# A change to a kernel

A Trainium2 kernel in raw Bass. Each change is traced through the code before it is run; then its result is given, and at the end why.

## The inputs

From the reference program:

~~~python
kernel_name = 'mk_recurrent_d1_jaxref_r8_f726b4'
_drawn_inputs = setup_inputs
def setup_inputs(seed: int=0):
    np.random.seed(seed)
    _w = jnp.asarray
    def _L0_attn_setup():
        import jax, jax.numpy as jnp
        import numpy as np
        D_MODEL = 128
        NUM_HEADS = 16
        D_K = D_MODEL // NUM_HEADS
        B, S = (4, 256)
        key = jax.random.key(seed)
        k1, k2, k3 = jax.random.split(key, 3)
        x = jax.random.normal(k1, (B, S, D_MODEL), dtype=jnp.float32)
        w_qkv = jax.random.normal(k2, (3, NUM_HEADS, D_K, D_MODEL), dtype=jnp.float32) / np.sqrt(D_MODEL)
        w_o = jax.random.normal(k3, (D_MODEL, D_MODEL), dtype=jnp.float32) / np.sqrt(D_MODEL)
        return {'x': x, 'w_qkv': w_qkv, 'w_o': w_o}
    _L0_attn_in = _L0_attn_setup()
    def _L0_ffn_setup():
        import jax, jax.numpy as jnp
        import numpy as np
        JITTER_EPS = 0.01
        def phi_routing(logits, jitter_eps=JITTER_EPS):
            m, sel = jax.lax.top_k(logits, 2)
            T, E = logits.shape
            m1 = m[:, :1]
            factor1 = jnp.maximum(jnp.abs(logits), m1)
            mask1 = (m1 - logits) / factor1 > 2.0 * jitter_eps
            p1 = jax.nn.softmax(jnp.where(mask1, -jnp.inf, logits), axis=-1)
            mult1 = jnp.take_along_axis(p1, sel[:, :1], axis=-1)
            m2 = m[:, 1:2]
            factor2 = jnp.maximum(jnp.abs(logits), m2)
            mask2 = (m2 - logits) / factor2 > 2.0 * jitter_eps
            drop_top1 = jnp.arange(E)[None, :] == sel[:, :1]
            p2 = jax.nn.softmax(jnp.where(mask2 | drop_top1, -jnp.inf, logits), axis=-1)
            mult2 = jnp.take_along_axis(p2, sel[:, 1:2], axis=-1)
            return (jnp.concatenate([mult1, mult2], axis=-1), sel)
        key = jax.random.key(seed)
        k = jax.random.split(key, 5)
        B, S, H, F, E = (1, 64, 128, 512, 8)
        return {'hidden_states': jax.random.normal(k[0], (B, S, H), jnp.float32), 'gate_w': jax.random.normal(k[1], (E, H), jnp.float32) * 0.02, 'w1': jax.random.normal(k[2], (E, F, H), jnp.float32) * 0.02, 'w2': jax.random.normal(k[3], (E, H, F), jnp.float32) * 0.02, 'w3': jax.random.normal(k[4], (E, F, H), jnp.float32) * 0.02}
    _L0_ffn_in = _L0_ffn_setup()
    _d = {'L0_attn_x': _L0_attn_in['x'], 'L0_attn_w_qkv': _L0_attn_in['w_qkv'], 'L0_attn_w_o': _L0_attn_in['w_o'], 'L0_ffn_gate_w': _L0_ffn_in['gate_w'], 'L0_ffn_w1': _L0_ffn_in['w1'], 'L0_ffn_w2': _L0_ffn_in['w2'], 'L0_ffn_w3': _L0_ffn_in['w3']}
    _x0 = _d['L0_attn_x']
    _d['L0_attn_x'] = jax.random.normal(jax.random.fold_in(jax.random.key(seed), 1), (1, 2048, 128), dtype=_x0.dtype)
    del _x0
    return _d
def setup_inputs(seed=0):
    import zlib
    import numpy as np
    out = dict(_drawn_inputs(seed))
    spreads = {}
    factors = {'L0_attn_w_qkv': 8.0,
     'L0_attn_w_o': 8.0,
     'L0_ffn_gate_w': 8.0,
     'L0_ffn_w1': 8.0,
     'L0_ffn_w2': 8.0,
     'L0_ffn_w3': 8.0}
    for name, (base, spread) in spreads.items():
        noise = np.random.default_rng([zlib.crc32(name.encode()), seed]).standard_normal(out[name].shape)
        drawn = base * np.exp(spread * noise) if base else spread * noise
        out[name] = jnp.asarray(drawn.astype(out[name].dtype))
    for name, factor in factors.items():
        out[name] = (out[name] * factor).astype(out[name].dtype)
    return out
~~~

## The kernel

This version passes the check below. Parts that the changes do not touch are left out, as marked.

~~~python
from contextlib import ExitStack
import concourse.bass as bass
from concourse import mybir
F32 = mybir.dt.float32
BF16 = mybir.dt.bfloat16
U32 = mybir.dt.uint32
I32 = mybir.dt.int32
ALU = mybir.AluOpType
ACT = mybir.ActivationFunctionType
AX = mybir.AxisListType
P = 128
T = 2048
NT = T // P
D = 128
H = 16
DK = D // H
HG = 4
NG = H // HG
CW = 512
NC = T // CW
TC = CW // P
NPART = 3
SK = NPART * NPART * DK
SKM = SK + NPART
VW = 2 * DK
E = 8
F = 512
FC = F // P
MT = (2 * T + E * (P - 1)) // P
NEG = -3.0e38
EPS = 1e-5
JITTER2 = 2.0 * 0.01
SCALE = DK ** -0.5
UNITS = [(c, j) for c in range(NC) for j in range(TC * (c + 1))]
UNIT_AT = {u: q for q, u in enumerate(UNITS)}
NU = len(UNITS)
NPAIR = 2 * NU
def unit_columns(c, j):
    first = P * max(0, j - TC * c)
    return first, CW - first
def max_items():
    items, due = [], []
    for s in range(NC):
        for c in range(s + 1):
            for i in range(s * TC, (s + 1) * TC):
                for h in range(HG):
                    items.append(("block", i, c, h))
                    if due and len(items) >= due[0][0]:
                        items.append(("turn", due.pop(0)[1]))
        due.append((len(items) + 7, s))
    return items + [("turn", s) for _, s in due]
ITEMS = max_items()
NI = len(ITEMS)
TURN_AT = {it[1]: n for n, it in enumerate(ITEMS) if it[0] == "turn"}
LAST_BLOCK = {s: max(n for n, it in enumerate(ITEMS) if it[0] == "block" and it[1] // TC == s) for s in range(NC)}
LAST_OF_KEYS = {c: max(n for n, it in enumerate(ITEMS) if it[0] == "block" and it[2] == c) for c in range(NC)}
def block_width(i, c):
    return CW if c < i // TC else P * (i % TC + 1)
def item_cost(it):
    return block_width(it[1], it[2]) + 60 if it[0] == "block" else 60
def max_share():
    total_u = sum(unit_columns(*u)[1] + 60 for u in UNITS)
    total_i = sum(item_cost(it) for it in ITEMS)
    share, n, done_u, done_i = [], 0, 0, 0
    for u in UNITS:
        done_u += unit_columns(*u)[1] + 60
        n0 = n
        while n < NI and done_i < total_i * done_u / total_u / 0.93:
            done_i += item_cost(ITEMS[n])
            n += 1
        share.append((n0, n))
    return share
SHARE = max_share()
PROJECT_AT = {UNIT_AT[(c + 1, 0)] + 7: c for c in range(NC - 1)}
GATE_AT = NU - 5
def build(nc, x, wqkvT, woT, gateT, w1T, w3T, w2T, out):
    ctx = ExitStack()
    with ctx:
        def sb(name, shape, dt=F32):
            return ctx.enter_context(nc.sbuf_tensor(name, shape, dt))
        def sem(name):
            return ctx.enter_context(nc.semaphore(name))
        qparts = nc.dram_tensor("qparts", [NC, NPART, DK, H, CW], BF16, kind="Internal").ap()
        kparts = nc.dram_tensor("kparts", [NC, DK, NPART, H, CW], BF16, kind="Internal").ap()
        mparts = nc.dram_tensor("mparts", [NC, NPART, H, CW], BF16, kind="Internal").ap()
        attn_raw = nc.dram_tensor("attn_raw", [NG - 1, P, T], F32, kind="Internal").ap()
        slot_x = nc.dram_tensor("slot_x", [MT * P, D], F32, kind="Internal").ap()
        slot_y = nc.dram_tensor("slot_y", [MT * P, D], F32, kind="Internal").ap()
        psS = ctx.enter_context(nc.psum_tensor("psS", [P, 4, CW], F32))
        psM = ctx.enter_context(nc.psum_tensor("psM", [P, 3, CW], F32))
        psO = ctx.enter_context(nc.psum_tensor("psO", [P, CW], F32))
        X = sb("X", [P, NT, D])
        xn = sb("xn", [P, NT, D])
        xnT = sb("xnT", [P, T])
        wqkv_sb = sb("wqkv_sb", [P, 3 * D])
# ... lines 96 to 100 left out
        stats = sb("stats", [P, NT, 6])
        mv = sb("mv", [P, NT, 2])
        var_eps = sb("var_eps", [P, NT])
        minus_half = sb("minus_half", [P, TC])
        rstd = sb("rstd", [P, NT])
        ident = sb("ident", [P, P])
        identb = sb("identb", [P, P], BF16)
        behind = sb("behind", [P, P], BF16)
        before = sb("before", [P, P])
        ones = sb("ones", [P, P])
        causal = sb("causal", [P, CW])
        zeros = sb("zeros", [P, D])
        Vp = sb("Vp", [P, NT, H, VW])
        rest = sb("rest", [P, 2, CW])
        QA = sb("QA", [P, NC, HG, CW], BF16)
        KA = sb("KA", [P, NC, HG, CW], BF16)
        QB = sb("QB", [P, NC, HG, CW], BF16)
        KB = sb("KB", [P, NC, HG, CW], BF16)
        VA = sb("VA", [P, NT, HG, VW])
        probs = sb("probs", [P, 2, HG, CW])
        junk = sb("junk", [P, 3, CW], BF16)
        QP = QA[:, :, 0:NPART, :]
        KP = probs[:, :, :, :].rearrange("p b h n -> p (b h n)").bitcast(BF16)[:, 0:NC * NPART * CW].rearrange(
# ... lines 124 to 129 left out
        orow = xnT[:, :].rearrange("p (c n) -> p c n", c=NC)
# ... lines 131 to 135 left out
        xn_ok = sem("xn_ok")
        var_ok = sem("var_ok")
        rstd_ok = sem("rstd_ok")
# ... lines 139 to 157 left out
        m_mm = sem("m_mm")
# ... lines 159 to 167 left out
        o_row = sem("o_row")
        o_out = sem("o_out")
        route = Route(nc, sb, sem)
        ffn = Ffn(nc, sb, sem, probs[:, :, :, :].rearrange("p b h n -> p (b h) n"))
        fin = Final(nc, sem, QB, KB, Vp, orow)
        def group(g):
            return bass.ds(g * HG, HG)
        block = ctx.enter_context(nc.Block())
        @block.sync
        def _(sp):
            def load_k(dst, g, p, done):
                sp.dma_start(dst[0:SK, p, :, :].rearrange("r h n -> r (h n)"),
                             kparts[p, :, :, group(g), :].rearrange("k j h n -> (k j) (h n)").unsqueeze(0)
                             .to_broadcast([NPART, NPART * DK, HG * CW])).then_inc(done, 16)
            def load_q(dst, g, p, done):
                sp.dma_start(dst[0:SK, p, :, :].rearrange("r h n -> r (h n)"),
                             qparts[p, :, :, group(g), :].rearrange("i k h n -> (i k) (h n)").unsqueeze(1)
                             .to_broadcast([NPART * DK, NPART, HG * CW])).then_inc(done, 16)
            def load_m(g, p, done):
                sp.dma_start(QA[SK:SKM, p, :, :].rearrange("a h n -> a (h n)"),
                             mparts[p, :, group(g), :].rearrange("a h n -> a (h n)")).then_inc(done, 16)
            def store_m(g, s):
                sp.dma_start(mparts[s, :, group(g), :].rearrange("a h (i n) -> a (h i) n", n=P),
                             mturn[:, s, :]).then_inc(m_out, 16)
            def store_o(g, c):
                sp.dma_start(attn_raw[bass.ds(g, 1), :, c * CW:(c + 1) * CW].rearrange("a p n -> (a p) n"),
                             orow[:, c, :]).then_inc(o_out, 16)
            sp.sem_inc(o_out, 1)
            for k in range(NC):
                sp.dma_start(X[:, TC * k:TC * (k + 1), :],
                             x[k * CW:(k + 1) * CW, :].rearrange("(i p) d -> p i d", p=P)).then_inc(x_in[k], 16)
            for k in range(NC):
                sp.wait_ge(p3_ok, 2 * k + 1)
                for j in range(NPART):
                    sp.dma_start(kparts[k, :, j, :, :], KP[:, k, j, :]
                                 ).then_inc(parts_out[k], 16)
                sp.wait_ge(p3_ok, 2 * k + 2)
                sp.dma_start(qparts[k].rearrange("i k h n -> (k h) i n"), QP[:, k, :, :]).then_inc(parts_out[k], 16)
                sp.wait_ge(parts_out[k], 64)
                load_k(KB, 0, k, kb_in[k])
                load_q(QB, 0, k, qb_in[k])
            sp.wait_ge(route.zeroed, 1)
            sp.dma_start(slot_x.rearrange("(i p) d -> p i d", p=P),
                         zeros[:, :].unsqueeze(1).to_broadcast([P, MT, D])).then_inc(route.filled, 16)
            sp.wait_ge(kset, 1)
            for p in range(NC):
                load_k(KA, 0, p, ka_in[p])
                load_q(QA, 0, p, qa_in[p])
            for s in range(NC):
                sp.wait_ge(m_red, TURN_AT[s] + 1)
                store_m(0, s)
                sp.wait_ge(m_mm, LAST_BLOCK[s] + 1)
                load_q(QB, 1, s, qb_in[s])
                sp.wait_ge(m_out, 16 * (s + 1))
                load_m(0, s, qa_in[s])
            for p in range(NC):
                load_k(KB, 1, p, kb_in[p])
            with sp.Fori(0, NG - 1) as g:
                nxt = (g + 2) % NG
                for c in range(NC):
                    if c == NC - 1:
                        for p in range(NC - 1):
                            q = UNIT_AT[(c, TC * p + TC - 1)]
                            sp.wait_ge(s_mm, NPAIR * g + 2 * q + 2)
                            load_k(KA, g + 1, p, ka_in[p])
                            sp.wait_ge(m_mm, NI * (g + 1) + LAST_OF_KEYS[p] + 1)
                            load_k(KB, nxt, p, kb_in[p])
                    sp.wait_ge(m_red, NI * (g + 1) + TURN_AT[c] + 1)
                    store_m(g + 1, c)
                    load_q(QB, nxt, c, qb_in[c])
# ... lines 238 to 245 left out
                    load_m(g + 1, c, qa_in[c])
                    sp.wait_ge(o_row, NC * g + c + 2)
                    store_o(g, c)
            ffn.sp(sp, slot_x, slot_y, route)
            sp.wait_ge(o_out, 16 * (NG - 1) * NC + 1)
            sp.wait_ge(va_in, NG * NC)
            fin.sp(sp, attn_raw, out, o_row, NC * (NG - 1) + 1)
        @block.gpsimd
        def _(pool):
            nc.gpsimd.memset(ident[:, :], 0.0).then_inc(cst, 1)
            nc.gpsimd.memset(ones[:, :], 1.0).then_inc(cst, 1)
            nc.gpsimd.memset(causal[:, :], 0.0).then_inc(cst, 1)
            nc.gpsimd.memset(zeros[:, :], 0.0).then_inc(route.zeroed, 1)
            nc.gpsimd.memset(minus_half[:, :], -0.5).then_inc(cst, 1)
            pool.wait_ge(cst, 4)
# ... lines 261 to 272 left out
            for k in range(NC):
                pool.wait_ge(var_ok, k + 1)
                nc.gpsimd.tensor_tensor(rstd[:, TC * k:TC * k + TC], var_eps[:, TC * k:TC * k + TC],
                                        minus_half[:, 0:TC], ALU.pow).then_inc(rstd_ok, 1)
            route.pool_constants(pool)
            nc.gpsimd.memset(Vp[:, :, :, :], 1.0).then_inc(v_set, 1)
# ... lines 279 to 281 left out
            for n in range(2 * NC):
                dst = (KP, QP)[n % 2]
                pool.wait_ge(p2_ok, n + 1)
                nc.gpsimd.tensor_tensor(dst[:, n // 2, 2, :], rest[:, n % 2, :], dst[:, n // 2, 1, :],
                                        ALU.subtract).then_inc(p3_ok, 1)
            def place_v(g, p):
                nc.gpsimd.tensor_copy(VA[:, p * TC:(p + 1) * TC, :, :],
                                      Vp[:, p * TC:(p + 1) * TC, group(g), :]).then_inc(va_in, 1)
            def cut_maxima(gm, s):
                wait_apart(pool, m_full, gm * NC + s + 1, l_passed)
                nc.gpsimd.tensor_copy(msplit[:, s, 0, :], mfull[:, s, :]).then_inc(m_chain, 1)
                pool.wait_ge(m_chain, gm * (3 * NC) + 3 * s + 1)
                nc.gpsimd.tensor_tensor(mrest[:, s, :], mfull[:, s, :], msplit[:, s, 0, :],
                                        ALU.subtract).then_inc(m_chain, 1)
                wait_apart(pool, m_chain, gm * (3 * NC) + 3 * s + 2, l_passed)
                nc.gpsimd.tensor_copy(msplit[:, s, 1, :], mrest[:, s, :]).then_inc(m_chain, 1)
                pool.wait_ge(m_chain, gm * (3 * NC) + 3 * s + 3)
                nc.gpsimd.tensor_tensor(msplit[:, s, 2, :], mrest[:, s, :], msplit[:, s, 1, :],
                                        ALU.subtract).then_inc(m_cut, 1)
            for p in range(NC):
                pool.wait_ge(v_ok, p + 1)
# ... lines 303 to 305 left out
            for s, upto in enumerate((4, 12, 22, 2 * NT)):
# ... lines 307 to 309 left out
                cut_maxima(0, s)
            with pool.Fori(0, NG - 1) as g:
                for s in range(NC - 1):
                    cut_maxima(g + 1, s)
# ... lines 314 to 319 left out
            for p in range(NC):
                pool.wait_ge(qb_in[p], 16 * (NG + 1))
                pool.wait_ge(kb_in[p], 16 * (NG + 1))
            for n in range(2 * NT):
                fin.gather(pool, route, slot_y, n)
        @block.scalar
        def _(act):
            act.sem_inc(o_row, 1)
            act.dma_start(wqkv_sb[:, :], wqkvT).then_inc(w_in, 16)
            act.dma_start(gate_sb[:, :], gateT).then_inc(w_in, 16)
            act.dma_start(wo_sb[:, :], woT).then_inc(w_in, 16)
            for k in range(NC):
                act.wait_ge(xt_ps, k + 1)
                nc.scalar.activation(xnT[:, k * CW:(k + 1) * CW], psS[:, k, :], ACT.Copy).then_inc(xt_ok, 1)
            act.wait_ge(v_set, 1)
            for n in range(2 * NC):
                dst = (KP, QP)[n % 2]
                act.wait_ge(qk_ps, n + 1)
                nc.scalar.activation(dst[:, n // 2, 0, :], psM[:, n % 3, :], ACT.Copy).then_inc(p1_ok, 1)
                act.wait_ge(r1_ok, n + 1)
                nc.scalar.activation(dst[:, n // 2, 1, :], rest[:, n % 2, :], ACT.Copy).then_inc(p2_ok, 1)
                if n % 2:
                    k = n // 2
                    act.wait_ge(v_ps, k + 1)
                    nc.scalar.activation(Vp[:, k * TC:(k + 1) * TC, :, 0:DK],
                                         psS[:, k, :].rearrange("p (j h w) -> p j h w", j=TC, h=H),
                                         ACT.Copy).then_inc(v_ok, 1)
            route.act(act)
            act.dma_start(W1[:, :].rearrange("p (e f) -> p e f", e=E), w1T.rearrange("e p f -> p e f")).then_inc(ew_in, 16)
            act.dma_start(W3[:, :].rearrange("p (e f) -> p e f", e=E), w3T.rearrange("e p f -> p e f")).then_inc(ew_in, 16)
            for e in range(E):
                act.dma_start(W2[:, e * FC * D:(e + 1) * FC * D].rearrange("p (c d) -> p c d", c=FC),
                              w2T[e].rearrange("(c p) d -> p c d", p=P)).then_inc(ew_in, 16)
            def evacuate(g, c):
                act.wait_ge(o_mm, g * NU + UNIT_AT[(c, TC * c + TC - 1)] + 1)
                act.wait_ge(o_out, g * (16 * NC) + 1)
                nc.scalar.activation(orow[:, c, :], psO[:, :], ACT.Copy).then_inc(o_row, 1)
            def exps(g):
                for q, (c, j) in enumerate(UNITS):
                    if isinstance(g, int) and q == GATE_AT:
                        fin.act(act)
                    first, w = unit_columns(c, j)
                    for p in range(2):
                        act.wait_ge(s_mm, g * NPAIR + 2 * q + p + 1)
                        if p == 0 and q >= 2:
                            act.wait_ge(o_mm, g * NU + q - 1)
                        nc.scalar.activation(probs[:, q % 2, 2 * p:2 * p + 2, 0:w], psS[:, 2 * p:2 * p + 2, 0:w],
                                             ACT.Exp, scale=SCALE).then_inc(s_exp, 1)
                        if p == 0 and j == 0 and c > 0:
                            evacuate(g, c - 1)
                evacuate(g, NC - 1)
            with act.Fori(0, NG - 1) as g:
                exps(g)
            ffn.act(act, psS, psM)
            exps(NG - 1)
        @block.vector
        def _(dve):
            chain = [0]
            def link(ins):
                chain[0] += 1
                ins.then_inc(dve_c, 1)
                dve.wait_ge(dve_c, chain[0])
            nc.vector.memset(mpart[:, :, :, :], NEG)
            nc.vector.memset(psO[:, :], 0.0).then_inc(o_zero, 1)
            for k in range(NC):
                dve.wait_ge(x_in[k], 16)
                for i in range(TC * k, TC * k + TC):
                    last = nc.vector.bn_stats(stats[:, i, :], X[:, i, :])
                link(last)
                for i in range(TC * k, TC * k + TC):
                    last = nc.vector.bn_aggr(mv[:, i, :], stats[:, i, :])
                link(last)
                nc.vector.tensor_scalar(var_eps[:, TC * k:TC * k + TC], mv[:, TC * k:TC * k + TC, 1], EPS, None,
                                        ALU.add).then_inc(var_ok, 1)
                dve.wait_ge(rstd_ok, k + 1)
                for i in range(TC * k, TC * k + TC):
                    last = nc.vector.tensor_scalar(xn[:, i, :], X[:, i, :], mv[:, i, 0:1], rstd[:, i:i + 1],
                                                   ALU.subtract, ALU.mult)
                last.then_inc(xn_ok, 1)
            for n in range(2 * NC):
                dst = (KP, QP)[n % 2]
                dve.wait_ge(p1_ok, n + 1)
                if n >= 2:
                    dve.wait_ge(p3_ok, n - 1)
                nc.vector.tensor_tensor(rest[:, n % 2, :], psM[:, n % 3, :], dst[:, n // 2, 0, :],
                                        ALU.subtract).then_inc(r1_ok, 1)
            dve.wait_ge(lg_ps, 1)
            route.dve(dve, link, psO)
            def max_item(gm, n):
                it = ITEMS[n]
                if ITEMS[n][0] == "block" and ITEMS[n][2] == ITEMS[n][1] // TC:
                    wait_apart(dve, m_mm, gm * NI + n + 1, d_passed)
                else:
                    dve.wait_ge(m_mm, gm * NI + n + 1)
                if it[0] == "turn":
                    if not isinstance(gm, int):
                        dve.wait_ge(m_out, gm * (16 * NC))
                    nc.vector.tensor_copy(mturn[:, it[1], :], psM[:, n % 3, :].bitcast(BF16)[0:NPART * HG * TC, 0:P]
                                          ).then_inc(m_red, 1)
                    return
                _, i, c, h = it
                w = block_width(i, c)
                if c < i // TC:
                    nc.vector.tensor_reduce(out=mpart[:, h, i, c:c + 1], in_=psM[:, n % 3, :], axis=AX.X,
                                            op=ALU.max).then_inc(m_red, 1)
                else:
                    nc.vector.tensor_tensor_reduce(
                        out=junk[:, n % 3, 0:w], in0=psM[:, n % 3, 0:w], in1=causal[:, CW - w:], scale=1.0, scalar=NEG,
                        op0=ALU.add, op1=ALU.max, accum_out=mpart[:, h, i, c:c + 1]).then_inc(m_red, 1)
                if n in LAST_BLOCK.values():
                    s = i // TC
                    dve.wait_ge(m_red, gm * NI + n + 1)
                    nc.vector.tensor_reduce(out=mfull[:, s, :].rearrange("p (h i) -> p h i", h=HG),
                                            in_=mpart[:, :, s * TC:(s + 1) * TC, :], axis=AX.X,
                                            op=ALU.max).then_inc(m_full, 1)
# ... lines 435 to 443 left out
        def _(pe):
            pe.wait_ge(cst, 10)
            for k in range(NC):
                pe.wait_ge(xn_ok, k + 1)
                for i in range(TC):
                    last = nc.tensor.transpose(psS[:, k, i * P:(i + 1) * P], xn[:, k * TC + i, :], ident[:, :])
                last.then_inc(xt_ps, 1)
            pe.wait_ge(w_in, 48)
            for k in range(NC):
# ... lines 453 to 459 left out
                for i in range(TC):
                    last = nc.tensor.matmul(psS[:, k, i * D:(i + 1) * D], xnT[:, k * CW + i * P:k * CW + (i + 1) * P],
                                            wqkv_sb[:, 2 * D:3 * D], start=True, stop=True)
                last.then_inc(v_ps, 1)
            for i in range(NT):
                last = nc.tensor.matmul(psO[:, i * E:(i + 1) * E], xnT[:, i * P:(i + 1) * P], gate_sb[:, :],
                                        start=True, stop=True)
            last.then_inc(lg_ps, 1)
            route.pe(pe, psO, before, ones)
            def max_item(gm, n):
                it = ITEMS[n]
                if n >= 3:
                    pe.wait_ge(m_red, gm * NI + n - 2)
                elif not (isinstance(gm, int) and gm == 0):
                    pe.wait_ge(m_red, gm * NI)
                if it[0] == "turn":
                    wait_apart(pe, m_cut, gm * NC + it[1] + 1, p_passed)
                    nc.tensor.transpose(psM[:, n % 3, :].bitcast(BF16)[0:NPART * HG * TC, 0:P],
                                        msplit[:, it[1], :, :].rearrange("p a m -> p (a m)"), identb[:, :]
                                        ).then_inc(m_mm, 1)
                    return
                _, i, c, h = it
                if i % TC == 0 and h == 0:
                    if c == 0:
                        pe.wait_ge(qb_in[i // TC], gm * 16 + 16)
                    if c == i // TC:
                        pe.wait_ge(kb_in[c], gm * 16 + 16)
                w = block_width(i, c)
                nc.tensor.matmul(psM[:, n % 3, 0:w], QB[0:SK, i // TC, h, i % TC * P:(i % TC + 1) * P],
                                 KB[0:SK, c, h, 0:w], start=True, stop=True).then_inc(m_mm, 1)
            def scores(g, q, p):
                c, j = UNITS[q]
                first, w = unit_columns(c, j)
                if q >= 1:
                    pe.wait_ge(s_exp, g * NPAIR + 2 * q + p - 1)
                if j == 0 and p == 0:
                    pe.wait_ge(qa_in[c], g * 32 + 32)
                if j == TC * c and p == 0:
                    pe.wait_ge(ka_in[c], g * 16 + 16)
                for u in range(2):
                    h = 2 * p + u
                    last = nc.tensor.matmul(psS[:, h, 0:w], KA[0:SKM, j // TC, h, j % TC * P:(j % TC + 1) * P],
                                            QA[0:SKM, c, h, first:CW],
                                            start=True, stop=j < TC * c)
                    if j >= TC * c:
                        last = nc.tensor.matmul(psS[:, h, 0:P], identb[:, :], behind[:, :], start=False, stop=True)
                last.then_inc(s_mm, 1)
            def weigh(g, q):
                c, j = UNITS[q]
                first, w = unit_columns(c, j)
                pe.wait_ge(s_exp, g * NPAIR + 2 * q + 2)
                if j == TC * c:
                    pe.wait_ge(va_in, g * NC + c + 1)
                if j == 0:
                    pe.wait_ge(o_row, g * NC + c + 1)
                for h in range(HG):
                    last = nc.tensor.matmul(psO[32 * h:32 * h + VW, first:CW], VA[:, j, h, :], probs[:, q % 2, h, 0:w],
                                            start=(j == 0), stop=(j == TC * c + TC - 1))
                last.then_inc(o_mm, 1)
            def attention(g, with_max):
                for q in range(NU):
                    if not with_max and q in PROJECT_AT:
                        fin.project(pe, PROJECT_AT[q], psM, wo_sb)
                    n0, n1 = SHARE[q] if with_max else (0, 0)
                    mid = n0 + (n1 - n0) // 2
                    scores(g, q, 0)
                    for n in range(n0, mid):
                        max_item(g + 1, n)
                    if q:
                        weigh(g, q - 1)
                    scores(g, q, 1)
                    for n in range(mid, n1):
                        max_item(g + 1, n)
                weigh(g, NU - 1)
            pe.wait_ge(v_ok, NC)
            pe.wait_ge(o_zero, 1)
            for n in range(NI):
                max_item(0, n)
            with pe.Fori(0, NG - 1) as g:
                attention(g, True)
            pe.wait_ge(o_row, NC * (NG - 1) + 1)
            pe.wait_ge(m_red, NI * NG)
            pe.wait_ge(ew_in, 16 * (2 + E))
            ffn.pe(pe, ident, psS, psM, psO, W1, W3, W2, route)
            attention(NG - 1, False)
            fin.project(pe, NC - 1, psM, wo_sb)
def wait_apart(eng, sem, value, passed):
    eng.wait_ge(sem, value)
    if not isinstance(value, int):
        eng.sem_inc(passed, 1)
class Route:
    def __init__(self, nc, sb, sem):
        self.nc = nc
        t = lambda name, dt=F32: sb("rt_" + name, [P, NT, E], dt)
        self.L, self.L2, self.oh1, self.oh2, self.oh = t("L"), t("L2"), t("oh1"), t("oh2"), t("oh")
        self.key, self.absl, self.d1, self.d2 = t("key"), t("absl"), t("d1"), t("d2")
        self.fac, self.keep, self.e1, self.e2 = t("fac"), t("keep"), t("e1"), t("e2")
        self.desc = sb("rt_desc", [P, E])
        self.m1, self.m2, self.k1, self.k2 = (sb(f"rt_{n}", [P, NT]) for n in ("m1", "m2", "k1", "k2"))
        self.s1, self.s2, self.w1, self.w2 = (sb(f"rt_{n}", [P, NT]) for n in ("s1", "s2", "w1", "w2"))
        self.cum = [sb(f"rt_cum{b}", [P, 8 + NT, E]) for b in range(2)]
        self.pre = t("pre")
        self.tot = t("tot")
        self.slot = t("slot")
        self.over = sb("rt_over", [P, E, NT])
        self.steps = sb("rt_steps", [P, NT])
        self.tiles = [sb(f"rt_tiles{b}", [P, 4 + E]) for b in range(2)]
        self.ntile = sb("rt_ntile", [P, E])
        self.base = sb("rt_base", [P, E])
        self.sf = [sb(f"rt_sf{b}", [P, NT]) for b in range(2)]
        self.si = [sb(f"rt_si{b}", [P, NT], I32) for b in range(2)]
        self.tau = sb("rt_tau", [P, MT])
        self.tcmp = sb("rt_tcmp", [P, MT, E - 1])
        self.texp = sb("rt_texp", [P, MT])
        self.tile_expert = sb("rt_tile_expert", [P, MT], I32)
        self.zeroed = sem("rt_zeroed")
        self.filled = sem("rt_filled")
        self.cst = sem("rt_cst")
        self.d_ok = sem("rt_d_ok")
        self.e_ok = sem("rt_e_ok")
        self.oh_ok = sem("rt_oh_ok")
        self.pre_ps = sem("rt_pre_ps")
        self.slots_ok = sem("rt_slots_ok")
        self.scattered = sem("rt_scattered")
    def pool_constants(self, pool):
        nc = self.nc
        nc.gpsimd.iota(self.desc[:, :], [[-1, E]], base=E, channel_multiplier=0,
                       allow_small_or_imprecise_dtypes=True).then_inc(self.cst, 1)
        nc.gpsimd.iota(self.steps[:, :], [[P, NT]], base=0, channel_multiplier=0,
                       allow_small_or_imprecise_dtypes=True).then_inc(self.cst, 1)
        nc.gpsimd.iota(self.tau[:, :], [[1, MT]], base=0, channel_multiplier=0,
                       allow_small_or_imprecise_dtypes=True).then_inc(self.cst, 1)
    def act(self, act):
        act.wait_ge(self.d_ok, 1)
        self.nc.scalar.activation(self.e1[:, :, :], self.d1[:, :, :], ACT.Exp, scale=-1.0).then_inc(self.e_ok, 1)
        act.wait_ge(self.d_ok, 2)
        self.nc.scalar.activation(self.e2[:, :, :], self.d2[:, :, :], ACT.Exp, scale=-1.0).then_inc(self.e_ok, 1)
    def pe(self, pe, psO, before, ones):
        nc = self.nc
        pe.wait_ge(self.oh_ok, 1)
        ohf = self.oh[:, :, :].rearrange("p i e -> p (i e)")
        nc.tensor.matmul(psO[:, 128:256], before[:, :], ohf, start=True, stop=True)
        nc.tensor.matmul(psO[:, 256:384], ones[:, :], ohf, start=True, stop=True).then_inc(self.pre_ps, 1)
    def dve(self, dve, link, psO):
        nc = self.nc
        v = nc.vector
        A = lambda t: t[:, :, :]
# ... lines 607 to 624 left out
        v.tensor_tensor(A(self.oh), A(self.oh1), A(self.oh2), ALU.add).then_inc(self.oh_ok, 1)
        v.tensor_tensor(A(self.d1), over_e(self.m1), A(self.L), ALU.subtract).then_inc(self.d_ok, 1)
        v.scalar_tensor_tensor(out=A(self.absl), in0=A(self.L), scalar=-1.0, in1=A(self.L), op0=ALU.mult, op1=ALU.max)
        link(v.tensor_tensor(A(self.key), over_e(self.m2), A(self.L), ALU.subtract))
# ... lines 629 to 677 left out
    def pool_slots(self, pool):
        pool.wait_ge(self.slots_ok, 3)
        pool.wait_ge(self.filled, 16)
    def scatter(self, pool, xn, slot_x, n):
        i, b = n // 2, n % 2
        pool.indirect_dma_start(
            out=slot_x, out_offset=bass.IndirectOffsetOnAxis(ap=self.si[b][:, i:i + 1].bitcast(U32), axis=0),
            in_=xn[:, i, :], in_offset=None).then_inc(self.scattered, 16)
class Ffn:
    STEPS = MT + 3
    FIRST, BODY = 6, 6
    AHEAD = 2
    def __init__(self, nc, sb, sem, probs):
        self.nc = nc
        self.xg = sb("ff_xg", [P, 3, D])
        self.xT = sb("ff_xT", [P, 2, P])
        self.sg = probs[:, 0:2, :]
        self.hh = probs[:, 2:4, :]
        self.hT = probs[:, 4:6, :]
        self.y = sb("ff_y", [P, 3, D])
        self.x_in = [sem(f"ff_x_in{u}") for u in range(3)]
        self.y_out = [sem(f"ff_y_out{u}") for u in range(3)]
        self.t_mm = sem("ff_t_mm")
        self.t_ok = sem("ff_t_ok")
        self.u1_mm = sem("ff_u1_mm")
        self.u3_mm = sem("ff_u3_mm")
        self.g_ok = sem("ff_g_ok")
        self.h_ok = sem("ff_h_ok")
        self.ht_mm = sem("ff_ht_mm")
        self.ht_ok = sem("ff_ht_ok")
        self.y_mm = sem("ff_y_mm")
        self.y_ok = sem("ff_y_ok")
    def steps(self, eng, step):
        for s in range(self.FIRST):
            step(s, s, s // 3)
        n = (MT - self.AHEAD - self.FIRST) // self.BODY
        rest = self.FIRST + n * self.BODY
        with eng.Fori(0, n) as it:
            for v in range(self.BODY):
                step(it * self.BODY + (self.FIRST + v), self.FIRST + v, it * 2 + (self.FIRST + v) // 3)
        for s in range(rest, self.STEPS):
            step(s, s, s // 3)
    @staticmethod
    def live(s, lag):
        return not isinstance(s, int) or 0 <= s - lag < MT
    @staticmethod
    def wait(eng, sem, value):
        if not isinstance(value, int) or value > 0:
            eng.wait_ge(sem, value)
    def sp(self, sp, slot_x, slot_y, route):
        sp.wait_ge(route.scattered, 16 * 2 * NT)
        def load(s, v, k):
            if isinstance(s, int):
                if s >= MT:
                    return
                if s >= 3:
                    sp.wait_ge(self.t_mm, s - 2)
                src = slot_x[s * P:(s + 1) * P, :]
            else:
                sp.wait_ge(self.t_mm, s - 2)
                src = slot_x[bass.ds(s * P, P), :]
            sp.dma_start(self.xg[:, v % 3, :], src).then_inc(self.x_in[v % 3], 16)
        def step(s, v, k):
            load(s + self.AHEAD, v + self.AHEAD, k)
            if self.live(s, 3):
                sp.wait_ge(self.y_ok, s - 2)
                dst = slot_y[(s - 3) * P:(s - 2) * P, :] if isinstance(s, int) else slot_y[bass.ds((s - 3) * P, P), :]
                sp.dma_start(dst, self.y[:, v % 3, :]).then_inc(self.y_out[v % 3], 16)
        for s in range(self.AHEAD):
            load(s, s, 0)
        self.steps(sp, step)
    def pe(self, pe, ident, psS, psM, psO, W1, W3, W2, route):
        nc = self.nc
        def weights(tau):
            at = route.tile_expert[0:1, tau:tau + 1] if isinstance(tau, int) else route.tile_expert[0:1, bass.ds(tau, 1)]
            return pe.value_load(at, min_val=0, max_val=E - 1)
        def step(s, v, k):
# ... lines 755 to 767 left out
            if self.live(s, 2):
# ... lines 769 to 771 left out
                for c in range(FC):
                    last = nc.tensor.transpose(psM[:, b, c * P:(c + 1) * P], self.hh[:, b, c * P:(c + 1) * P],
                                               ident[:, :])
                last.then_inc(self.ht_mm, 1)
            if self.live(s, 3):
                b = (v - 3) % 2
# ... lines 778 to 780 left out
                for c in range(FC):
                    last = nc.tensor.matmul(psO[:, 0:D], self.hT[:, b, c * P:(c + 1) * P],
                                            W2[:, bass.ds(e * (FC * D) + c * D, D)], start=(c == 0), stop=(c == FC - 1))
                last.then_inc(self.y_mm, 1)
        pe.wait_ge(route.slots_ok, 3)
        self.steps(pe, step)
        pe.wait_ge(self.h_ok, MT)
        pe.wait_ge(self.y_ok, MT)
    def dve(self, dve, psS, psM, psO):
        nc = self.nc
        def step(s, v, k):
            if self.live(s, 0):
                dve.wait_ge(self.t_mm, s + 1)
                self.wait(dve, self.u3_mm, s - 1)
                nc.vector.tensor_copy(self.xT[:, v % 2, :], psM[:, 2, 0:P]).then_inc(self.t_ok, 1)
            if self.live(s, 1):
                b = (v - 1) % 2
                dve.wait_ge(self.g_ok, s)
                dve.wait_ge(self.u3_mm, s)
                self.wait(dve, self.ht_mm, s - 2)
                nc.vector.tensor_tensor(self.hh[:, b, :], self.sg[:, b, :], psS[:, 2 * b + 1, :],
                                        ALU.mult).then_inc(self.h_ok, 1)
            if self.live(s, 3):
                dve.wait_ge(self.y_mm, s - 2)
                if isinstance(s, int):
                    self.wait(dve, self.y_out[v % 3], 16 * (k - 1))
                else:
                    dve.wait_ge(self.y_out[v % 3], k * 16 - 16)
                nc.vector.tensor_copy(self.y[:, v % 3, :], psO[:, 0:D]).then_inc(self.y_ok, 1)
        self.steps(dve, step)
    def act(self, act, psS, psM):
        nc = self.nc
        def step(s, v, k):
            if self.live(s, 1):
                b = (v - 1) % 2
                act.wait_ge(self.u1_mm, s)
                self.wait(act, self.h_ok, s - 2)
                nc.scalar.activation(self.sg[:, b, :], psS[:, 2 * b, :], ACT.Silu).then_inc(self.g_ok, 1)
            if self.live(s, 2):
                b = (v - 2) % 2
                act.wait_ge(self.ht_mm, s - 1)
                self.wait(act, self.y_mm, s - 3)
                nc.scalar.activation(self.hT[:, b, :], psM[:, b, :], ACT.Copy).then_inc(self.ht_ok, 1)
        self.steps(act, step)
    def pool(self, pool):
        for u in range(3):
            pool.wait_ge(self.y_out[u], 16 * (MT // 3))
class Final:
    def __init__(self, nc, sem, QB, KB, Vp, orow):
        self.nc = nc
        halves = []
        for stack in (QB, KB):
            flat = stack[:, :, :, :].rearrange("p c h n -> p (c h n)").bitcast(F32)
            halves += [flat[:, b * T:(b + 1) * T] for b in range(2)]
        tiled = [half.rearrange("p (i d) -> p i d", d=D) for half in halves]
        self.rows = tiled[0:2]
        self.gate = tiled[2]
        self.res = tiled[3]
        self.orow = orow
        flat = Vp[:, :, :, :].rearrange("p i h w -> p (i h w)")
        self.num, self.den = (flat[:, b * T:(b + 1) * T] for b in range(2))
        self.rows_in = sem("fn_rows_in")
        self.mix_ok = sem("fn_mix_ok")
        self.gate_ok = sem("fn_gate_ok")
        self.nd_in = sem("fn_nd_in")
        self.nd_last = [sem(f"fn_nd_last{c}") for c in range(NC)]
        self.attn_ok = sem("fn_attn_ok")
        self.proj_mm = sem("fn_proj_mm")
        self.res_ok = sem("fn_res_ok")
        self.out_ok = sem("fn_out_ok")
    def gather(self, pool, route, slot_y, n):
        i, b = n // 2, n % 2
        pool.indirect_dma_start(
            out=self.rows[b][:, i, :], out_offset=None, in_=slot_y,
            in_offset=bass.IndirectOffsetOnAxis(ap=route.si[b][:, i:i + 1].bitcast(U32), axis=0),
        ).then_inc(self.rows_in, 16)
    def sp(self, sp, attn_raw, out, o_row, rows_before):
        first = (NG - 1) * HG * DK
        for dst, r in ((self.num, 0), (self.den, DK)):
            sp.dma_start(dst[0:first, :],
                         attn_raw.rearrange("g (h r) n -> (g h) r n", r=32)[:, r:r + DK, :]).then_inc(self.nd_in, 16)
        for c in range(NC):
            cols = slice(c * CW, (c + 1) * CW)
            sp.wait_ge(o_row, rows_before + c + 1)
            for h in range(HG):
                for dst, r in ((self.num, 0), (self.den, DK)):
                    sp.dma_start(dst[first + h * DK:first + (h + 1) * DK, cols],
                                 self.orow[32 * h + r:32 * h + r + DK, c, :]).then_inc(self.nd_last[c], 16)
        for c in range(NC):
            sp.wait_ge(self.res_ok, c + 1)
            sp.dma_start(out[c * CW:(c + 1) * CW, :].rearrange("(i p) d -> p i d", p=P),
                         self.res[:, c * TC:(c + 1) * TC, :]).then_inc(self.out_ok, 16)
        sp.wait_ge(self.out_ok, 16 * NC)
    def act(self, act):
        act.wait_ge(self.mix_ok, 1)
        self.nc.scalar.activation(self.gate, self.gate, ACT.Silu).then_inc(self.gate_ok, 1)
    def dve(self, dve, link, route, psM, X):
        nc = self.nc
        def normalise(c):
            cols = slice(c * CW, (c + 1) * CW)
            dve.wait_ge(self.nd_last[c], 16 * 2 * HG)
            link(nc.vector.reciprocal(self.den[:, cols], self.den[:, cols]))
            nc.vector.tensor_tensor(self.num[:, cols], self.num[:, cols], self.den[:, cols],
                                    ALU.mult).then_inc(self.attn_ok, 1)
        def mix():
            dve.wait_ge(self.rows_in, 16 * 2 * NT)
            for i in range(NT):
                last = nc.vector.tensor_scalar(self.rows[0][:, i, :], self.rows[0][:, i, :], route.w1[:, i:i + 1], None,
                                               ALU.mult)
            link(last)
            for i in range(NT):
                last = nc.vector.scalar_tensor_tensor(out=self.gate[:, i, :], in0=self.rows[1][:, i, :],
                                                      scalar=route.w2[:, i:i + 1], in1=self.rows[0][:, i, :],
                                                      op0=ALU.mult, op1=ALU.add)
            last.then_inc(self.mix_ok, 1)
        def residual(c):
            tiles = slice(c * TC, (c + 1) * TC)
            dve.wait_ge(self.proj_mm, c + 1)
            if c == 0:
                dve.wait_ge(self.gate_ok, 1)
            link(nc.vector.tensor_tensor(self.res[:, tiles, :], self.gate[:, tiles, :],
                                         psM[:, c % 3, :].rearrange("p (i d) -> p i d", d=D), ALU.mult))
            nc.vector.tensor_tensor(self.res[:, tiles, :], self.res[:, tiles, :], X[:, tiles, :],
                                    ALU.add).then_inc(self.res_ok, 1)
        dve.wait_ge(self.nd_in, 32)
        for c in range(NC - 1):
            normalise(c)
        mix()
        for c in range(NC - 1):
            residual(c)
        normalise(NC - 1)
        residual(NC - 1)
    def project(self, pe, c, psM, wo_sb):
        pe.wait_ge(self.attn_ok, c + 1)
        if c >= 3:
            pe.wait_ge(self.res_ok, c - 2)
        for i in range(TC):
            last = self.nc.tensor.matmul(psM[:, c % 3, i * D:(i + 1) * D],
                                         self.num[:, c * CW + i * P:c * CW + (i + 1) * P], wo_sb[:, :],
                                         start=True, stop=True)
        last.then_inc(self.proj_mm, 1)
def kernel(L0_attn_x, L0_attn_w_qkv, L0_attn_w_o, L0_ffn_gate_w, L0_ffn_w1, L0_ffn_w2, L0_ffn_w3):
    import numpy as np
    import concourse.bacc as bacc
    from concourse.bass_utils import run_bass_kernel_spmd
    def flat(a, *axes):
        a = np.asarray(a)
        return np.ascontiguousarray(a.transpose(*axes) if axes else a)
# ... lines 929 to 940 left out
    args = {n: nc.dram_tensor(n, a.shape, F32, kind="ExternalInput").ap() for n, a in arrays.items()}
    args["out"] = nc.dram_tensor("out", (T, D), F32, kind="ExternalOutput").ap()
# ... lines 943 to 946 left out
~~~

## The check

Each version is built for the chip and then run in the instruction-level simulator with its race detector on. The run must end, and the outputs must be finite and agree with the reference within bounds. A version can fail by a data race, a semaphore race, a deadlock, NaN or inf, wrong values, a read of memory that it has not written, or a refusal by the build. The simulator fills memory that was never written with NaN and refuses most reads of bytes that still belong to an earlier tile.

## Change 1, to the kernel above

~~~diff
--- before.py
+++ after.py
@@ -65,7 +65,7 @@
     for u in UNITS:
         done_u += unit_columns(*u)[1] + 60
         n0 = n
-        while n < NI and done_i < total_i * done_u / total_u / 0.93:
+        while n < NI and done_i < total_i * done_u / total_u / 0.98:
             done_i += item_cost(ITEMS[n])
             n += 1
         share.append((n0, n))
@@ -206,13 +206,13 @@
                 sp.wait_ge(parts_out[k], 64)
                 load_k(KB, 0, k, kb_in[k])
                 load_q(QB, 0, k, qb_in[k])
-            sp.wait_ge(route.zeroed, 1)
-            sp.dma_start(slot_x.rearrange("(i p) d -> p i d", p=P),
-                         zeros[:, :].unsqueeze(1).to_broadcast([P, MT, D])).then_inc(route.filled, 16)
             sp.wait_ge(kset, 1)
             for p in range(NC):
                 load_k(KA, 0, p, ka_in[p])
                 load_q(QA, 0, p, qa_in[p])
+            sp.wait_ge(route.zeroed, 1)
+            sp.dma_start(slot_x.rearrange("(i p) d -> p i d", p=P),
+                         zeros[:, :].unsqueeze(1).to_broadcast([P, MT, D])).then_inc(route.filled, 16)
             for s in range(NC):
                 sp.wait_ge(m_red, TURN_AT[s] + 1)
                 store_m(0, s)
@@ -345,8 +345,11 @@
                                          psS[:, k, :].rearrange("p (j h w) -> p j h w", j=TC, h=H),
                                          ACT.Copy).then_inc(v_ok, 1)
             route.act(act)
+            act.wait_ge(m_mm, 64)
             act.dma_start(W1[:, :].rearrange("p (e f) -> p e f", e=E), w1T.rearrange("e p f -> p e f")).then_inc(ew_in, 16)
+            act.wait_ge(m_mm, 90)
             act.dma_start(W3[:, :].rearrange("p (e f) -> p e f", e=E), w3T.rearrange("e p f -> p e f")).then_inc(ew_in, 16)
+            act.wait_ge(m_mm, 120)
             for e in range(E):
                 act.dma_start(W2[:, e * FC * D:(e + 1) * FC * D].rearrange("p (c d) -> p c d", c=FC),
                               w2T[e].rearrange("(c p) d -> p c d", p=P)).then_inc(ew_in, 16)
@@ -372,6 +375,8 @@
                 exps(g)
             ffn.act(act, psS, psM)
             exps(NG - 1)
+            act.wait_ge(o_row, NC * NG + 1)
+            fin.place(act, fin.num, 0, NC - 1)
         @block.vector
         def _(dve):
             chain = [0]
@@ -379,6 +384,12 @@
                 chain[0] += 1
                 ins.then_inc(dve_c, 1)
                 dve.wait_ge(dve_c, chain[0])
+            def normalise(k):
+                dve.wait_ge(rstd_ok, k + 1)
+                for i in range(TC * k, TC * k + TC):
+                    last = nc.vector.tensor_scalar(xn[:, i, :], X[:, i, :], mv[:, i, 0:1], rstd[:, i:i + 1],
+                                                   ALU.subtract, ALU.mult)
+                last.then_inc(xn_ok, 1)
             nc.vector.memset(mpart[:, :, :, :], NEG)
             nc.vector.memset(psO[:, :], 0.0).then_inc(o_zero, 1)
             for k in range(NC):
@@ -391,11 +402,9 @@
                 link(last)
                 nc.vector.tensor_scalar(var_eps[:, TC * k:TC * k + TC], mv[:, TC * k:TC * k + TC, 1], EPS, None,
                                         ALU.add).then_inc(var_ok, 1)
-                dve.wait_ge(rstd_ok, k + 1)
-                for i in range(TC * k, TC * k + TC):
-                    last = nc.vector.tensor_scalar(xn[:, i, :], X[:, i, :], mv[:, i, 0:1], rstd[:, i:i + 1],
-                                                   ALU.subtract, ALU.mult)
-                last.then_inc(xn_ok, 1)
+                if k:
+                    normalise(k - 1)
+            normalise(NC - 1)
             for n in range(2 * NC):
                 dst = (KP, QP)[n % 2]
                 dve.wait_ge(p1_ok, n + 1)
@@ -521,14 +530,16 @@
                     if not with_max and q in PROJECT_AT:
                         fin.project(pe, PROJECT_AT[q], psM, wo_sb)
                     n0, n1 = SHARE[q] if with_max else (0, 0)
-                    mid = n0 + (n1 - n0) // 2
+                    cuts = [n0 + (n1 - n0) * k // 3 for k in range(4)]
                     scores(g, q, 0)
-                    for n in range(n0, mid):
+                    for n in range(cuts[0], cuts[1]):
+                        max_item(g + 1, n)
+                    scores(g, q, 1)
+                    for n in range(cuts[1], cuts[2]):
                         max_item(g + 1, n)
                     if q:
                         weigh(g, q - 1)
-                    scores(g, q, 1)
-                    for n in range(mid, n1):
+                    for n in range(cuts[2], cuts[3]):
                         max_item(g + 1, n)
                 weigh(g, NU - 1)
             pe.wait_ge(v_ok, NC)
@@ -826,6 +837,7 @@
         for u in range(3):
             pool.wait_ge(self.y_out[u], 16 * (MT // 3))
 class Final:
+    FIRST = (NG - 1) * HG * DK
     def __init__(self, nc, sem, QB, KB, Vp, orow):
         self.nc = nc
         halves = []
@@ -854,18 +866,20 @@
             out=self.rows[b][:, i, :], out_offset=None, in_=slot_y,
             in_offset=bass.IndirectOffsetOnAxis(ap=route.si[b][:, i:i + 1].bitcast(U32), axis=0),
         ).then_inc(self.rows_in, 16)
+    def place(self, eng, dst, r, c):
+        for h in range(HG):
+            eng.dma_start(dst[self.FIRST + h * DK:self.FIRST + (h + 1) * DK, c * CW:(c + 1) * CW],
+                          self.orow[32 * h + r:32 * h + r + DK, c, :]).then_inc(self.nd_last[c], 16)
     def sp(self, sp, attn_raw, out, o_row, rows_before):
-        first = (NG - 1) * HG * DK
+        first = self.FIRST
         for dst, r in ((self.num, 0), (self.den, DK)):
             sp.dma_start(dst[0:first, :],
                          attn_raw.rearrange("g (h r) n -> (g h) r n", r=32)[:, r:r + DK, :]).then_inc(self.nd_in, 16)
         for c in range(NC):
-            cols = slice(c * CW, (c + 1) * CW)
             sp.wait_ge(o_row, rows_before + c + 1)
-            for h in range(HG):
-                for dst, r in ((self.num, 0), (self.den, DK)):
-                    sp.dma_start(dst[first + h * DK:first + (h + 1) * DK, cols],
-                                 self.orow[32 * h + r:32 * h + r + DK, c, :]).then_inc(self.nd_last[c], 16)
+            self.place(sp, self.den, DK, c)
+            if c < NC - 1:
+                self.place(sp, self.num, 0, c)
         for c in range(NC):
             sp.wait_ge(self.res_ok, c + 1)
             sp.dma_start(out[c * CW:(c + 1) * CW, :].rearrange("(i p) d -> p i d", p=P),
@@ -878,7 +892,7 @@
         nc = self.nc
         def normalise(c):
             cols = slice(c * CW, (c + 1) * CW)
-            dve.wait_ge(self.nd_last[c], 16 * 2 * HG)
+            dve.wait_ge(self.nd_last[c], 32)
             link(nc.vector.reciprocal(self.den[:, cols], self.den[:, cols]))
             nc.vector.tensor_tensor(self.num[:, cols], self.num[:, cols], self.den[:, cols],
                                     ALU.mult).then_inc(self.attn_ok, 1)
~~~

### Trace

1. The hunks in diff order.
   - `max_share`: divisor 0.93 becomes 0.98, so `SHARE` shifts.
   - SP: the `slot_x` zero fill (`route.filled`) moves behind the `kset` wait and the KA/QA loads.
   - ACT: waits on `m_mm` at 64, 90 and 120 go before the W1, W3 and W2 loads.
   - ACT tail: waits `o_row` at `NC * NG + 1`, then `fin.place(act, fin.num, 0, NC - 1)`.
   - DVE: `xn` normalisation becomes a function and runs one chunk late.
   - PE `attention`: items are cut in three, and `scores(g, q, 1)` comes before `weigh(g, q - 1)`.
   - `Final`: `FIRST` and `place` are new; SP places all den pieces and num for c < 3.
   - `Final.dve`: the `nd_last[c]` wait goes from `16 * 2 * HG` to 32.

2. `SHARE`. Does every item still get issued? At the last unit `done_u == total_u`, so the bound is `total_i / 0.98`, above `total_i`, and the loop ends only at `n == NI`. NI is 16 * (1+2+3+4) + 4 = 164. The cuts are `n0 + (n1 - n0) * k // 3`, with cuts[0] = n0 and cuts[3] = n1. No item is skipped or repeated, and order is unchanged. This closes.

3. The moved fill. The bytes of `zeros` are still guarded by `sp.wait_ge(route.zeroed, 1)`, and the scatter's consumer waits `pool.wait_ge(self.filled, 16)`. SP now reaches the fill only after `kset`. The line that raises `kset` is left out, so its place relative to `pool_slots` cannot be fixed; the KA/QA loads themselves add no wait. Nothing printed forms a cycle.

4. The ACT waits on `m_mm`. Can PE reach 120 while ACT is held? PE's prologue runs `max_item(0, n)` for 164 items. Item n waits `m_red` from DVE, and its turns wait `m_cut` from Pool; `qb_in` and `kb_in` come from SP. ACT's contributions, `v_ok` and `e_ok` among them, precede the new waits. So 64, 90 and 120 arrive without later ACT work. PE alone increments `m_mm` in its order. PE waits `ew_in` only at 16 * 10 after the Fori, which ACT supplies beforehand. This closes.

5. The delayed normalisation. For k = 0 only `var_ok` is raised; at k = 1, after chunk 1's var_eps, `normalise(0)` waits `rstd_ok` >= 1; at k = 3 `normalise(2)` runs, then `normalise(3)` waits 4. Pool waits `var_ok, k + 1` and needs nothing from `xn`, so no cycle. `mv` of the chunk was waited through `link`, and chunks use distinct columns of `stats`, `mv`, `rstd` and `xn`. `xn_ok` still counts 1 to 4 in chunk order.

6. The PE reorder. `scores(g, q, 1)` waits `s_exp` at `g * 40 * 2 + 2q`, with NU = 4+8+12+16 = 40. That means both exps of unit q-1 are finished. Those need only s_mm of unit q-1 and `o_mm` for unit q-3, whose weigh was issued earlier. The wait also protects psS banks 2 and 3 from being overwritten before the exp reads them. Then `weigh(q-1)` waits the same 2q.
   At a chunk boundary, say q = 4 (c = 1, j = 0), ACT runs the p = 0 exp, then `evacuate(g, 0)` waiting on weigh(3). PE's scores(4, 1) needs exps only through unit 3, so weigh(3) is reached. weigh(4) waits `o_row`, which that evacuation gives. The probs slot q % 2 stays protected by `act.wait_ge(o_mm, g * NU + q - 1)`. No cycle.

7. Can items ahead of weigh stall? Their `qb_in` and `kb_in` thresholds for g+1 come from earlier loads; DVE's turn waits `m_out` at `gm * 64`, from stores of earlier iterations, and Pool cuts follow `m_full`. SP waits for `o_row` only after storing the current chunk. Some SP and Pool loop lines are left out, but no printed line makes an item depend on the delayed weigh.

8. ACT's tail. `o_row` starts at 1 and gains 4 in each of 4 groups, ending at 17 = `NC * NG + 1`. SP's last threshold is 13 + 4 = 17 too. Thus orow chunk 3 is complete before either engine copies it. Destination rows are 96 to 127, from FIRST = 3 * 4 * 8, disjoint from rows 0:96 of the bulk load. ACT is a legal DMA issuer. SP's and ACT's pieces write den and num respectively, without overlap.

9. Now the count on `nd_last[c]`. `place` loops `for h in range(HG)`, four DMAs, each `.then_inc(self.nd_last[c], 16)`. For c = 0, 1, 2, SP calls it for den and num: 8 DMAs, 128. For c = 3, SP sends 4 and ACT 4, again 128. Yet DVE waits `self.nd_last[c], 32`. Does anything else complete the other six? `nd_in` at 32 covers only rows 0:96. `o_row` orders the sources before the DMAs, not their completion. SP issues the eight back to back with no intervening wait.

10. Run c = 0. The semaphore starts at 0, and eight unordered completions can each add to it. Any two of them, or partial increments from several, can satisfy 32. The Trainium skill's DMA page says completion is not FIFO per issuing engine, and that DMAs in flight sharing one semaphore can fill one another's count. So 32 does not identify the first two den pieces, and even those two would cover only rows 96–111. For c = 3 the contributions even come from two issuing engines.

11. After that wait, `reciprocal(self.den[:, cols], ...)` reads and writes all 128 partitions, including rows 112–127, while their DMA writes may still land; `num` rows 96–127 are likewise unprotected at the multiply. This data race follows the ambiguous wait. Later project would use possibly stale values. Vp was written earlier, with its ones and V columns, so stale bytes need not be NaN.

12. The decisive fault is the threshold of 32 against 128. The wait is met by differing increments first, at `normalise(0)`; the data race on den and num comes on the next instruction, and wrong values are a further possible result. A semaphore race is the forecast, with a data race as the closest alternative. The other hunks close on their printed waits.

Verdict before the run: it fails with a semaphore race (chance of passing: 3 in 100).

### Result

The version failed with a semaphore race.

~~~text
SemaphoreRace: DVE (I-3276) waits for semaphore $188 fn_nd_last0 >= 32, which can be met by SP (I-471) (incremented it to 16), SP (I-472) (incremented it to 32) and also by SP (I-474) (incremented it to 64), SP (I-475) (incremented it to 80): on hardware the wait may pass after either.
~~~

## Trying a fix

Steps 9 to 12 found this fault: `fn_nd_last0 >= 32` in the message is the DVE wait of `normalise(0)`, met at I-472's 32 while SP goes on to 64 and 80. The wait has to count all eight pieces, `16 * 2 * HG` = 128, for every chunk.

~~~diff
--- before.py
+++ after.py
@@ -893,5 +893,5 @@
         def normalise(c):
             cols = slice(c * CW, (c + 1) * CW)
-            dve.wait_ge(self.nd_last[c], 32)
+            dve.wait_ge(self.nd_last[c], 16 * 2 * HG)
             link(nc.vector.reciprocal(self.den[:, cols], self.den[:, cols]))
             nc.vector.tensor_tensor(self.num[:, cols], self.num[:, cols], self.den[:, cols],
~~~

At 128 the wait needs every increment that `nd_last[c]` ever gets: eight from SP for chunks 0 to 2, four from SP and four from ACT for chunk 3. No uncounted increment is left, and both `den` and `num` have landed. ACT reaches its four pieces after `exps(NG - 1)`, which needs nothing from `normalise(NC - 1)`. The remaining risk is a second fault among the moved fill, the ACT waits and the PE reorder, hidden so far by this stop. Chance of passing: 85 in 100.

The patched version passed the check.

The pass confirms that 128 is the right count for `nd_last[c]`, and that the hidden second fault the forecast feared does not show in this check; the patched version was not run on a chip. The patch cures the fault and adds no order beyond the eight pieces that the next lines read. Every other hunk stays, though none was tested alone, and no printed line shows the slip again.

## Why change 1 failed

The Trainium skill's DMA page decides it: DMAs in flight on one semaphore can fill one another's count, so only the full total marks them all as landed. Before the change the wait held that total.

By the same page an HWDGE copy whose slowest dimension is 8 uses at most 8 engines, and the rest of its 16 is posted at once; four such copies could meet the short wait with no data landed (not run).

The trace in hindsight. Steps 9 and 10 decided it. One slip is in step 12, "the data race on den and num comes on the next instruction": the next instruction, `reciprocal`, touches only den; num is first read by the `tensor_tensor` after it, as step 11 says. Another is in step 6, "Those need only s_mm of unit q-1 and `o_mm` for unit q-3": where unit q-1 opens a chunk with c > 0, its p = 1 exp follows `evacuate`, which also needs `o_mm` of unit q-2 and `o_out` of the earlier groups. That weigh is issued one unit earlier and those stores do not depend on this group, so the step's conclusion stands. The patched version differs from the failing one only in the wait, so under this check the reorder in step 6, the ACT tail in step 8 and the other hunks hold together. Steps 3 and 7 rested partly on left-out lines, and that pass settles them for the simulator only. The stale den and num data of step 11 were not seen in a run; the patched version's wait orders both.

To carry over. When a change regroups DMAs that share one completion semaphore or edits the wait on it, recount the increments from all issuing engines. Before the data is read, the wait must count the full 16 of every DMA that can be in flight on the semaphore by then, unless that DMA's increment is ordered after the wait or after the increments that the wait counts. An increment that the wait does not count is safe only when it is ordered after the wait or after the increments that the wait counts.
